# A change to a kernel

A Trainium2 kernel in raw Bass. Each change is traced through the code before it is run; then its result is given, and at the end why.

## The inputs

From the reference program:

~~~python
kernel_name = 'mk_rec_standalone_d1_rec_r8_1f0f46'
_drawn_inputs = setup_inputs
def setup_inputs(seed: int=0):
    np.random.seed(seed)
    _w = jnp.asarray
    def _rec_inputs():
        import jax
        import jax.numpy as jnp
        _rk = jax.random.key(seed)
        r_hist_items = -0.000161372 + 0.999968 * jax.random.normal(jax.random.fold_in(_rk, 1), (512, 200, 128), jnp.float32)
        r_hist_mask = jax.random.bernoulli(jax.random.fold_in(_rk, 2), 0.5013, (512, 200))
        r_hist_age_hours = jax.random.uniform(jax.random.fold_in(_rk, 3), (512, 200), jnp.float32, 0.0, 168)
        r_hist_popularity = jax.random.uniform(jax.random.fold_in(_rk, 4), (512, 200), jnp.float32, 0.0, 0.999999)
        return (r_hist_items, r_hist_mask, r_hist_age_hours, r_hist_popularity)
    r_hist_items, r_hist_mask, r_hist_age_hours, r_hist_popularity = _rec_inputs()
    def _L0_rec_setup():
        import jax, jax.numpy as jnp
        import numpy as np
        B, T, D = (512, 200, 128)
        K_SHORT = 5
        key = jax.random.key(seed)
        ks = jax.random.split(key, 8)
        hist_items = jax.random.normal(ks[0], (B, T, D), dtype=jnp.float32)
        hist_mask = jax.random.randint(ks[1], (B, T), 0, 2).astype(bool)
        hist_mask = hist_mask.at[:, 0].set(True)
        hist_age_hours = jax.random.uniform(ks[2], (B, T), dtype=jnp.float32) * 168.0
        hist_popularity = jax.random.uniform(ks[3], (B, T), dtype=jnp.float32)
        s = 1.0 / float(np.sqrt(D))
        Wq = jax.random.normal(ks[4], (D, D), dtype=jnp.float32) * s
        Wk = jax.random.normal(ks[5], (D, D), dtype=jnp.float32) * s
        Wv = jax.random.normal(ks[6], (D, D), dtype=jnp.float32) * s
        gate_w = jax.random.normal(ks[7], (1, 2), dtype=jnp.float32) * 0.5
        gate_b = jnp.zeros((1,), dtype=jnp.float32)
        ln_gamma = jnp.ones((D,), dtype=jnp.float32)
        ln_beta = jnp.zeros((D,), dtype=jnp.float32)
        decay_alpha = jnp.asarray(0.05, dtype=jnp.float32)
        return {'hist_items': hist_items, 'hist_mask': hist_mask, 'hist_age_hours': hist_age_hours, 'hist_popularity': hist_popularity, 'Wq': Wq, 'Wk': Wk, 'Wv': Wv, 'gate_w': gate_w, 'gate_b': gate_b, 'ln_gamma': ln_gamma, 'ln_beta': ln_beta, 'decay_alpha': decay_alpha}
    _L0_rec_all = _L0_rec_setup()
    _L0_rec_in = {k: v for k, v in _L0_rec_all.items() if k in ('Wq', 'Wk', 'Wv', 'gate_w', 'gate_b', 'ln_gamma', 'ln_beta', 'decay_alpha')}
    del _L0_rec_all
    return {'r_hist_items': r_hist_items, 'r_hist_mask': r_hist_mask, 'r_hist_age_hours': r_hist_age_hours, 'r_hist_popularity': r_hist_popularity, 'L0_rec_Wq': _L0_rec_in['Wq'], 'L0_rec_Wk': _L0_rec_in['Wk'], 'L0_rec_Wv': _L0_rec_in['Wv'], 'L0_rec_gate_w': _L0_rec_in['gate_w'], 'L0_rec_gate_b': _L0_rec_in['gate_b'], 'L0_rec_ln_gamma': _L0_rec_in['ln_gamma'], 'L0_rec_ln_beta': _L0_rec_in['ln_beta'], 'L0_rec_decay_alpha': _L0_rec_in['decay_alpha']}
def setup_inputs(seed=0):
    import zlib
    import numpy as np
    out = dict(_drawn_inputs(seed))
    spreads = {'L0_rec_ln_gamma': (1.0, 0.2), 'L0_rec_ln_beta': (0.0, 0.1)}
    factors = {'r_hist_popularity': 64.0, 'L0_rec_gate_w': 8.0}
    for name, (base, spread) in spreads.items():
        noise = np.random.default_rng([zlib.crc32(name.encode()), seed]).standard_normal(out[name].shape)
        drawn = base * np.exp(spread * noise) if base else spread * noise
        out[name] = jnp.asarray(drawn.astype(out[name].dtype))
    for name, factor in factors.items():
        out[name] = (out[name] * factor).astype(out[name].dtype)
    return out
~~~

## The kernel

This version passes the check below. Parts that the changes do not touch are left out, as marked.

~~~python
import concourse.bass as bass
from concourse import mybir
from concourse.alu_op_type import AluOpType as ALU
from contextlib import ExitStack
F32 = mybir.dt.float32
U8 = mybir.dt.uint8
I32 = mybir.dt.int32
U32 = mybir.dt.uint32
ACT = mybir.ActivationFunctionType
AX = mybir.AxisListType
NUSER, NITEM, D = 512, 200, 128
P = 128
LAST = 5
PU = 8
ROWS = NITEM // PU
TU = P // PU
NTILE = NUSER // TU
PAIR = 2
NPAIR = NTILE // PAIR
GP = 4
NGROUP = NPAIR // GP
SLOTS = 10
PROWS = PAIR * ROWS
CG = 4
LONE_ROW_AFTER = ROWS // 2 - CG
PUSERS = PAIR * TU
SLOTS_OF_GROUP = GP * PAIR
MEAN_AT = 2 * D
WX_BEHIND = 6
LAST_PAIR = NPAIR - 1
KEPT_AT, FIRST_KEPT = 6, 4
HALF = 12
HIDE_AT = 5
BIG, FLOOR, TINY = 3.0e38, -1.0e38, 1e-12
Q32 = 32
SCALE = float(D) ** -0.5
DOTS = 18
GPROD = ROWS - DOTS
GCHUNKS = ((0, 4), (4, GPROD))
POOL_IOTA = 6
POOL_CONSTANTS = 20
BLOCKS = P // Q32
GATE_STEP = 4
ST_AT = 2 * Q32
DVE_BANKS = 3
GROUP_ROWS = GP * PROWS
POOL_OWN = 3
def build(nc, items, mask, age, pop, Wq, Wk, Wv, gate_w, gate_b, gamma, beta, decay_alpha, out):
# ... lines 49 to 54 left out
    with ctx:
        def sb(name, shape, dt=F32):
            return ctx.enter_context(nc.sbuf_tensor(name, shape, dt))
        def bank(name):
            return ctx.enter_context(nc.psum_tensor(name, [P, 512], F32))
        def sem(name):
            return ctx.enter_context(nc.semaphore(name))
# ... lines 62 to 66 left out
        own = sb("own", [P, TU])
# ... lines 68 to 73 left out
        mask_f = sb("mask_f", [P, NTILE, ROWS])
# ... lines 75 to 91 left out
        mblk = sb("mblk", [P, 2, PAIR, ROWS, TU])
        pblk = sb("pblk", [P, 2, PAIR, ROWS, TU])
# ... lines 94 to 97 left out
        query = sb("query", [P, 2, PAIR, D])
        gprod = sb("gprod", [P, PAIR, GPROD * D])
# ... lines 100 to 104 left out
        ex = sb("ex", [P, PAIR, ROWS])
# ... lines 106 to 109 left out
        att_t = sb("att_t", [P, P])
# ... lines 111 to 117 left out
        ps_group = bank("ps_group")
        ps_fin = bank("ps_fin")
        hide_v, at = ps_dve[:, 0:GROUP_ROWS], GROUP_ROWS
# ... lines 121 to 141 left out
        mblk_ready = sem("mblk_ready")
        sum_done, sum_copied = sem("sum_done"), sem("sum_copied")
# ... lines 144 to 146 left out
        gprod_ready = sem("gprod_ready")
        dots_done, gsums_done = sem("dots_done"), sem("gsums_done")
        kept_ready, pmax_ready, pmax_turned = sem("kept_ready"), sem("pmax_ready"), sem("pmax_turned")
        numax_ready, nmax_ready = sem("numax_ready"), sem("nmax_ready")
        exp_done, pblk_ready = sem("exp_done"), sem("pblk_ready")
        wx_done, wx_copied, wx_folded = sem("wx_done"), sem("wx_copied"), sem("wx_folded")
        wsum_ready, den_done, rden_ready, scale_ready = (
            sem("wsum_ready"), sem("den_done"), sem("rden_ready"), sem("scale_ready"))
        att_t_ready, long_done = sem("att_t_ready"), sem("long_done")
        user_ready, bn_ready, mv_ready, var_ready = sem("user_ready"), sem("bn_ready"), sem("mv_ready"), sem("var_ready")
        rstd_ready, centred_ready, y_ready = sem("rstd_ready"), sem("centred_ready"), sem("y_ready")
# ... lines 158 to 160 left out
        def steps(step, last_step, first=0):
            for s in range(first, last_step + 1):
                step(s // GP, s % GP)
        def slots(slot, first=0):
            for n in range(first, NTILE + WX_BEHIND + 3):
                slot(n)
        def tile(n):
            return 0 <= n < NTILE
        def query_slot(n):
            return n if n < WX_BEHIND else n + 1
        def at(s, t):
            return (s * PAIR + t) % SLOTS
        def x_parts(n):
            return ((0, HALF), (HALF, ROWS)) if n == 0 else ((0, ROWS),)
        def x_wait(n, part):
            tiles = [m for m in range(n % SLOTS, n + 1, SLOTS) if len(x_parts(m)) > part]
            return (x_loaded if part == 0 else x_rest)[n % SLOTS], 16 * len(tiles)
        def has(s, back, n=NPAIR):
            return 0 <= s - back < n
        def sum_bank(s, t):
            return ps_acc[2 * (s * PAIR + t) % 3]
        def wx_bank(s, t):
            return ps_acc[(2 * (s * PAIR + t + WX_BEHIND) + 1) % 3]
        def mean_cols(s, t):
            return sum_bank(s, t)[:, MEAN_AT:MEAN_AT + TU]
        def rows(i, a, b):
            return x[:, i, a * D:b * D].rearrange("p (r d) -> p r d", d=D)
        @block.sync
        def _(sp):
            def store(q):
                sp.wait_ge(y_ready, q + 1)
                sp.dma_start(out[bass.ds(q * P, P), :], y[:, bass.ds(q, 1), :].rearrange("p q d -> p (q d)")
                             ).then_inc(y_stored, 16)
            def load(n):
                i = n % SLOTS
                if n >= SLOTS:
                    sp.wait_ge(wx_done, n - SLOTS + 1)
                for (a, b), loaded in zip(x_parts(n), (x_loaded, x_rest)):
                    sp.dma_start(x[:, i, a * D:b * D], items_t[n, :, a * D:b * D]).then_inc(loaded[i], 16)
            for j in range(BLOCKS // 2):
                sp.dma_start(mask_s[j * Q32:(j + 1) * Q32, :], mask_t[j, :, :]).then_inc(ld_mask_s, 16)
            load(0)
            for dst, src in ((wq, Wq), (wk, Wk)):
                sp.dma_start(dst[:, :], src).then_inc(ld_weights, 16)
            sp.dma_start(mask_u[:, :, :], mask_n).then_inc(ld_mask_u, 16)
            load(1)
            load(2)
            for j in range(BLOCKS):
                sp.dma_start(decay_s[j * Q32:(j + 1) * Q32, :], age_t[j, :, :]).then_inc(ld_age_s, 16)
            load(3)
            load(4)
            sp.dma_start(wv[:, :], Wv).then_inc(ld_wv, 16)
            load(5)
            sp.dma_start(gw[:, :], gate_w.broadcast_to([P, 2])).then_inc(ld_small, 16)
            sp.dma_start(gb[:, :], gate_b.unsqueeze(0).broadcast_to([P, 1])).then_inc(ld_small, 16)
            load(6)
            for dst, src in ((gam, gamma), (bet, beta)):
                sp.dma_start(dst[:, :], src.unsqueeze(0).broadcast_to([P, D])).then_inc(ld_norm, 16)
            for n in range(7, NTILE):
                load(n)
            for q in range(NGROUP):
                store(q)
            sp.wait_ge(y_stored, 16 * NGROUP)
        @block.gpsimd
        def _(pool):
            made = [0]
            def link(ins):
                made[0] += 1
                ins.then_inc(pool_setup, 1)
                pool.wait_ge(pool_setup, made[0])
            def select(ap, op, pattern, base, mult, fill):
                link(nc.gpsimd.affine_select(out=ap, in_=ap, compare_op=op, fill=fill, base=base,
                                             pattern=pattern, channel_multiplier=mult))
            def build_mblk(n):
                s, t = divmod(n, PAIR)
                if n >= 2 * PAIR:
                    pool.wait_ge(sum_done, n - 2 * PAIR + 1)
                nc.gpsimd.tensor_tensor(mblk[:, s % 2, t, :, :], own[:, :].unsqueeze(1).broadcast_to([P, ROWS, TU]),
                                        mask_f[:, n, :].unsqueeze(2).broadcast_to([P, ROWS, TU]), ALU.mult
                                        ).then_inc(mblk_ready, 1)
            def build_pblk(n):
                s, t = divmod(n, PAIR)
                pool.wait_ge(exp_done, n + 1)
                if n >= 2 * PAIR:
                    pool.wait_ge(wx_done, n - 2 * PAIR + 1)
                nc.gpsimd.tensor_tensor(pblk[:, s % 2, t, :, :], own[:, :].unsqueeze(1).broadcast_to([P, ROWS, TU]),
                                        ex[:, t, :].unsqueeze(2).broadcast_to([P, ROWS, TU]), ALU.mult
                                        ).then_inc(pblk_ready, 1)
            def products(n):
                s, t = divmod(n, PAIR)
                pool.wait_ge(query_ready, s * PAIR + t + 1)
                if has(s, 1):
                    pool.wait_ge(gsums_done, (s - 1) * PAIR + t + 1)
                r0 = DOTS
                for a, b in GCHUNKS:
                    nc.gpsimd.tensor_tensor(gprod[:, t, a * D:b * D].rearrange("p (r d) -> p r d", d=D),
                                            rows(at(s, t), r0 + a, r0 + b),
                                            query[:, s % 2, t, :].unsqueeze(1).broadcast_to([P, b - a, D]),
                                            ALU.mult).then_inc(gprod_ready, 1)
            def inverse_deviation(q):
                pool.wait_ge(var_ready, q + 1)
                nc.gpsimd.tensor_tensor(rstd[:, :], vare[:, :], half[:, :], ALU.pow).then_inc(rstd_ready, 1)
            link(nc.gpsimd.memset(own[:, :], 1.0))
            select(own[:, :], ALU.is_ge, [[-PU, TU]], 0, 1, 0.0)
            select(own[:, :], ALU.is_ge, [[PU, TU]], PU - 1, -1, 0.0)
            link(nc.gpsimd.tensor_copy(own_rows[:, :, :], own[:, :].unsqueeze(1).broadcast_to([P, CG * 2, TU])))
            link(nc.gpsimd.iota(user0[:, :], [[NITEM * P, NGROUP]], base=0, channel_multiplier=NITEM,
                                allow_small_or_imprecise_dtypes=True))
            link(nc.gpsimd.iota(pos[:, :, :], [[0, NGROUP], [1, LAST]], base=0, channel_multiplier=0,
                                allow_small_or_imprecise_dtypes=True))
            assert made[0] == POOL_IOTA
            link(nc.gpsimd.memset(fold[:, :], 0.0))
            for c in range(CG):
                select(fold[:, :], ALU.not_equal, [[-1, TU]], -32 * c, 1, 1.0)
            link(nc.gpsimd.memset(fold_odd[:, :], 0.0))
            for c in range(CG):
                select(fold_odd[:, :], ALU.not_equal, [[-1, TU]], -32 * c - TU, 1, 1.0)
            link(nc.gpsimd.memset(ident[:, :], 0.0))
            select(ident[:, :], ALU.not_equal, [[-1, P]], 0, 1, 1.0)
            link(nc.gpsimd.memset(ones[:, :], 1.0))
            link(nc.gpsimd.memset(half[:, :], -0.5))
            pool.wait_ge(mask_ready, 1)
            build_mblk(0)
            build_mblk(1)
            def gather(g):
                if has(g, 1):
                    pool.wait_ge(short_part, g * LAST)
                nc.gpsimd.tensor_copy(group_row[:, :], first_row[:, bass.ds(g, 1)]).then_inc(row_copied, 1)
                pool.wait_ge(row_copied, g + 1)
                pool.sem_inc(pool_passed, 1)
                nc.gpsimd.indirect_dma_start(
                    out=taken[:, :, :].rearrange("p i d -> p (i d)"), out_offset=None, in_=items_rows,
                    in_offset=bass.IndirectOffsetOnAxis(ap=group_row[:, :], axis=0)).then_inc(gathered, 16)
            def slot(n):
                g, i = divmod(n, SLOTS_OF_GROUP)
                if tile(n - WX_BEHIND + 1):
                    build_pblk(n - WX_BEHIND + 1)
                if i == 0 and has(g, 2, NGROUP):
                    inverse_deviation(g - 2)
                if tile(n + 2):
                    build_mblk(n + 2)
                if tile(n) and query_slot(n) == n:
                    products(n)
                if tile(n - 1) and query_slot(n - 1) == n:
                    products(n - 1)
                if i == 6 and g < NGROUP:
                    gather(g)
                if 1 <= n < 2 * NGROUP - 1:
                    gather_context(n + 1)
            def gather_context(j):
                q, (dst, src) = j // 2, ((pop_taken, pop_rows), (age_taken, age_rows))[j % 2]
                nc.gpsimd.indirect_dma_start(
                    out=dst[:, q, :], out_offset=None, in_=src,
                    in_offset=bass.IndirectOffsetOnAxis(ap=first_row[:, q:q + 1], axis=0)).then_inc(last_gathered, 16)
            pool.wait_ge(rows_ready, 1)
            gather_context(0)
            gather_context(1)
# ... lines 318 to 320 left out
        def _(pe):
            def sum_rows(dst, blk, s, t, col, loaded=()):
                for m in range(ROWS):
                    for a, part_loaded, count in loaded:
                        if a == m:
                            pe.wait_ge(part_loaded, count)
                    c = 32 * ((m + col) % CG)
                    ins = nc.tensor.matmul(dst[c:c + TU, 0:D], blk[:, s % 2, t, m, :], x[:, at(s, t), m * D:(m + 1) * D],
                                           start=(m < CG), stop=(m >= ROWS - CG))
                return ins
            def sum_row_pairs(dst, blk, s, t, col):
                for j in range(ROWS // 2):
                    c, m = 32 * ((j + col) % CG), 2 * j
                    nc.tensor.matmul(dst[c:c + 2 * TU, 0:2 * D], blk[:, s % 2, t, m:m + 2, :].rearrange("p r u -> p (r u)"),
                                     x[:, at(s, t), m * D:(m + 2) * D],
                                     start=(j < CG), stop=(j >= ROWS // 2 - CG and j != LONE_ROW_AFTER))
                c, m = 32 * ((LONE_ROW_AFTER + col) % CG), ROWS - 1
                return nc.tensor.matmul(dst[c:c + TU, 0:D], blk[:, s % 2, t, m, :], x[:, at(s, t), m * D:(m + 1) * D],
                                        start=False, stop=True)
            def make_mean(s, t):
                pe.wait_ge(sum_copied, s * PAIR + t + 1)
                nc.tensor.matmul(mean_cols(s, t), sums[:, t, :], fold[:, :], start=True, stop=True).then_inc(mean_done, 1)
            def make_query(s, t):
                pe.wait_ge(mean_copied, s * PAIR + t + 1)
                if not has(s, 1):
                    pe.wait_ge(wqk_ready, 1)
                if has(s, 1):
                    pe.wait_ge(dots_done, (s - 1) * PAIR + t + 1)
                nc.tensor.matmul(c_query[t], mean_p[:, t, :, :].rearrange("p u c -> p (u c)"), wqk[:, :],
                                 start=True, stop=True).then_inc(query_done, 1)
            def fold_pair(s):
                g, c = s // GP, PUSERS * (s % GP)
                if s % GP == 0:
                    if has(g, 1):
                        pe.wait_ge(att_t_ready, g)
                    else:
                        pe.wait_ge(wv_ready, 1)
                for t in range(PAIR):
                    pe.wait_ge(wx_copied, s * PAIR + t + 1)
                    users = ps_group[:, c + t * TU:c + (t + 1) * TU]
                    nc.tensor.matmul(users, wx[:, s % 2, t, 0:D], fold[:, :], start=True, stop=False)
                    ins = nc.tensor.matmul(users, wx[:, s % 2, t, D:2 * D], fold_odd[:, :], start=False, stop=True)
                ins.then_inc(wx_folded, 1)
            def masked_sums(n):
                s, t = divmod(n, PAIR)
                loaded = [(a, *x_wait(n, j)) for j, (a, b) in enumerate(x_parts(n))]
                pe.wait_ge(mblk_ready, n + 1)
                if n > WX_BEHIND + 1:
                    pe.wait_ge(wx_copied, n - WX_BEHIND - 1)
                sum_rows(sum_bank(s, t), mblk, s, t, 0, loaded).then_inc(sum_done, 1)
            def weighted_sums(n):
                s, t = divmod(n, PAIR)
                pe.wait_ge(pblk_ready, n + 1)
                if n > 2:
                    pe.wait_ge(wx_copied, n - 2)
                if tile(n + WX_BEHIND - 1):
                    pe.wait_ge(mean_copied, n + WX_BEHIND)
                sum_row_pairs(wx_bank(s, t), pblk, s, t, 1).then_inc(wx_done, 1)
            def sum_weights(g):
                pe.wait_ge(wsum_ready, g)
                if g == 1:
                    pe.wait_ge(gate_ready, 1)
                nc.tensor.matmul(ps_fin[:, 0:1], wsum_blk[:, :, :].rearrange("p t u -> p (t u)"), ones[:, :],
                                 start=True, stop=True).then_inc(den_done, 1)
            def make_long(g):
                pe.wait_ge(att_t_ready, g)
                nc.tensor.matmul(ps_fin[:, 256:384], att_t[:, :], wv_t[:, :], start=True, stop=True).then_inc(long_done, 1)
            def slot(n):
                g, i = divmod(n, SLOTS_OF_GROUP)
                w = n - WX_BEHIND
                if tile(n):
                    masked_sums(n)
                if n == 0:
                    pe.wait_ge(ld_weights, 32)
                    nc.tensor.matmul(ps_group[:, 0:D], wq[:, :], wk[:, :], start=True, stop=True).then_inc(wqk_done, 1)
                if i == 5 and g == NGROUP:
                    sum_weights(g)
                if tile(w):
                    weighted_sums(w)
                if tile(n - 1) and query_slot(n - 1) == n:
                    make_query(*divmod(n - 1, PAIR))
                if tile(n):
                    make_mean(*divmod(n, PAIR))
                if tile(n) and query_slot(n) == n:
                    make_query(*divmod(n, PAIR))
                if tile(w - 1) and w % PAIR == 0:
                    fold_pair(w // PAIR - 1)
                if i == 4 and 0 < g < NGROUP:
                    sum_weights(g)
                if i == 7 and 0 < g:
                    make_long(g)
                if n == 5:
                    pe.wait_ge(ld_wv, 16)
                    nc.tensor.transpose(ps_group[:, 0:D], wv[:, :], ident[:, :]).then_inc(wv_turned, 1)
            pe.wait_ge(pool_setup, POOL_CONSTANTS)
            pe.wait_ge(cnt_ready, 1)
            nc.tensor.matmul(ps_fin[:, 0:NTILE], own_rows[:, :, :].rearrange("p c u -> p (c u)"), cnt_p[:, :],
                             start=True, stop=True).then_inc(cnt_spread, 1)
            pe.wait_ge(dve_setup, DVE_BANKS)
            slots(slot)
        @block.scalar
        def _(act):
            def sum_products(n, a, b):
                s, t = divmod(n, PAIR)
                if a == 0 and has(s, 2):
                    act.wait_ge(kept_ready, s - 1)
                act.wait_ge(gprod_ready, (s * PAIR + t) * len(GCHUNKS) + (1 if b <= GCHUNKS[0][1] else 2))
                for r in range(a, b):
                    src = gprod[:, t, r * D:(r + 1) * D]
                    ins = nc.scalar.activation(src, src, ACT.Copy,
                                               accum_out=score[:, s % 2, t, DOTS + r:DOTS + r + 1])
                if b == GPROD:
                    ins.then_inc(gsums_done, 1)
            def copy_sums(n):
                s, t = divmod(n, PAIR)
                act.wait_ge(sum_done, s * PAIR + t + 1)
                if has(s, 1):
                    act.wait_ge(mean_done, (s - 1) * PAIR + t + 1)
                nc.scalar.activation(sums[:, t, :], sum_bank(s, t)[:, 0:D], ACT.Copy,
                                     scale=rcnt_rows[:, bass.ds(s * PAIR + t, 1)]).then_inc(sum_copied, 1)
            def copy_weighted(n):
                s, t = divmod(n, PAIR)
                if has(s, 2):
                    act.wait_ge(wx_folded, s - 1)
                act.wait_ge(wx_done, s * PAIR + t + 1)
                nc.scalar.activation(wx[:, s % 2, t, :], wx_bank(s, t)[:, 0:2 * D], ACT.Copy).then_inc(wx_copied, 1)
            def copy_mean(n):
                s, t = divmod(n, PAIR)
                act.wait_ge(mean_done, s * PAIR + t + 1)
                nc.scalar.activation(mean_p[:, t, :, :], mean_cols(s, t).unsqueeze(2).broadcast_to([P, TU, PU]), ACT.Copy
                                     ).then_inc(mean_copied, 1)
            def copy_query(n):
                s, t = divmod(n, PAIR)
                act.wait_ge(query_done, s * PAIR + t + 1)
                if has(s, 2):
                    act.wait_ge(gprod_ready, ((s - 2) * PAIR + t + 1) * len(GCHUNKS))
                nc.scalar.activation(query[:, s % 2, t, :], c_query[t], ACT.Copy).then_inc(query_ready, 1)
            def exponential(n):
                s, t = divmod(n, PAIR)
                act.wait_ge(nmax_ready, s + 1 + (t if s == LAST_PAIR else 0))
                if has(s, 1):
                    act.wait_ge(pblk_ready, (s - 1) * PAIR + t + 1)
                if s % GP == 0 and has(s, 1) and t == 0:
                    act.wait_ge(wsum_ready, s // GP)
                i = (s % GP) * PAIR + t
                nc.scalar.activation(ex[:, t, :], kept[:, t, 0:ROWS], ACT.Exp, bias=nmax_p[:, t:t + 1],
                                     accum_out=wsum[:, i:i + 1]).then_inc(exp_done, 1)
            def log_decay():
                act.wait_ge(alpha_ready, 1)
                act.wait_ge(ld_age_s, 16 * BLOCKS)
                nc.scalar.activation(decay_s[:, :], decay_s[:, :], ACT.Exp, scale=soft[:, 5:6]).then_inc(decay_exp, 1)
                act.wait_ge(decay_exp, 1)
                act.wait_ge(tiny_ready, 1)
                nc.scalar.activation(decay_s[:, :], decay_s[:, :], ACT.Ln, bias=tiny[:, :]).then_inc(decay_ln, 1)
            def exp_gate():
                act.wait_ge(gate_in, 1)
                nc.scalar.activation(st_v[:, 10:12, :], st_v[:, 8:10, :], ACT.Exp).then_inc(gate_exp, 1)
            def lead_slot(n):
                copy_sums(n)
                if tile(n - 1):
                    sum_products(n - 1, 0, 2)
                copy_mean(n)
                if tile(n - 1):
                    sum_products(n - 1, 2, GCHUNKS[0][1])
                copy_query(n)
                if tile(n - 1):
                    sum_products(n - 1, GCHUNKS[0][1], GPROD)
                if n == 2:
                    log_decay()
            def slot(n):
                w = n - WX_BEHIND
                if n < WX_BEHIND:
                    lead_slot(n)
                else:
                    if tile(n - 1) and query_slot(n - 1) == n:
                        copy_mean(n - 1)
                    if tile(n - 2) and query_slot(n - 2) == n - 1:
                        sum_products(n - 2, 0, 2)
                    elif n == WX_BEHIND + 1:
                        sum_products(n - 2, 0, 2)
                    if tile(n):
                        copy_sums(n)
                    if n > WX_BEHIND and tile(n - 2):
                        sum_products(n - 2, 2, GPROD)
                    if tile(n - 1) and query_slot(n - 1) == n:
                        copy_query(n - 1)
                    if n == PAIR * GATE_STEP + 2:
                        exp_gate()
                if n % PAIR == 0 and n >= 2 * PAIR and n < NTILE + 1:
                    exponential(n - 2 * PAIR)
                    exponential(n - 2 * PAIR + 1)
                if n == NTILE + 1:
                    exponential(NTILE - 2)
                if n == NTILE + 3:
                    exponential(NTILE - 1)
                if tile(w):
                    copy_weighted(w)
            for j in range(BLOCKS // 2, BLOCKS):
                act.dma_start(mask_s[j * Q32:(j + 1) * Q32, :], mask_t[j, :, :]).then_inc(ld_mask_s, 16)
            act.dma_start(da[:, :], decay_alpha.unsqueeze(0).broadcast_to([P, 1])).then_inc(ld_alpha, 16)
            nc.scalar.preload_act_table_set("natural_log_exp_and_others")
            act.wait_ge(sp_exp_in, 1)
            nc.scalar.activation(soft[:, 1:2], soft[:, 0:1], ACT.Exp).then_inc(sp_exp, 1)
            act.wait_ge(sp_ln_in, 1)
            nc.scalar.activation(soft[:, 3:4], soft[:, 2:3], ACT.Ln).then_inc(sp_ln, 1)
            act.wait_ge(rcnt_rows_ready, 1)
            slots(slot)
        @block.vector
        def _(dve):
            made = [0]
            def link(ins):
                made[0] += 1
                ins.then_inc(dve_setup, 1)
                dve.wait_ge(dve_setup, made[0])
            V = nc.vector
            CNT, LOW, FIRST, DEN, RDEN, SPOP, T0, Z, ZNEG, ZABS, EZNEG, EZABS, GATE = (st_v[:, n, :] for n in range(13))
            RDEN_S, SAGE, T1, Z_S, GDIV = (st[:, n, :] for n in range(5))
            def setup_mask():
                dve.wait_ge(ld_mask_s, 16 * BLOCKS)
                link(V.tensor_copy(hide_s[:, :], mask_s[:, :]))
                V.transpose(mask_f[:, :, :].rearrange("p g r -> p r g"),
                            hide_s[:, :].rearrange("p (q r) -> p r q", r=ROWS)).then_inc(mask_ready, 1)
            def setup_counts():
                dve.wait_ge(mask_ready, 1)
                V.tensor_reduce(cnt_p[:, :], mask_f[:, :, :], AX.X, ALU.add).then_inc(cnt_ready, 1)
            def setup_hidden():
                link(V.tensor_scalar(hide_s[:, :], hide_s[:, :], -1.0, BIG, ALU.add, ALU.mult))
            def setup_inverse_counts():
                dve.wait_ge(cnt_spread, 1)
                link(V.tensor_scalar(cnt_rows[:, :], ps_fin[:, 0:NTILE], 1e-6, None, ALU.add))
                V.reciprocal(rcnt_rows[:, :], cnt_rows[:, :]).then_inc(rcnt_rows_ready, 1)
            def setup_first_rows():
                dve.wait_ge(ld_mask_u, 16)
                link(V.tensor_reduce(CNT, mask_u[:, :, :], AX.X, ALU.add))
                link(V.tensor_scalar(CNT, CNT, 1.0, None, ALU.max))
                link(V.tensor_scalar(LOW, CNT, -float(LAST), None, ALU.add))
                link(V.tensor_scalar(FIRST, LOW, 0.0, None, ALU.max))
                dve.wait_ge(pool_setup, POOL_IOTA)
                V.tensor_tensor(first_row[:, :], FIRST, user0[:, :], ALU.add).then_inc(rows_ready, 1)
            def setup_wqk():
                dve.wait_ge(wqk_done, 1)
                V.tensor_scalar(wqk[:, :], ps_group[:, 0:D], SCALE, None, ALU.mult).then_inc(wqk_ready, 1)
            def setup_wv():
                dve.wait_ge(wv_turned, 1)
                V.tensor_copy(wv_t[:, :], ps_group[:, 0:D]).then_inc(wv_ready, 1)
            def setup_alpha():
                dve.wait_ge(ld_alpha, 16)
                V.scalar_tensor_tensor(out=soft[:, 0:1], in0=da[:, :], scalar=-1.0, in1=da[:, :],
                                       op0=ALU.mult, op1=ALU.min).then_inc(sp_exp_in, 1)
                dve.wait_ge(sp_exp, 1)
                V.tensor_scalar(soft[:, 2:3], soft[:, 1:2], 1.0, None, ALU.add).then_inc(sp_ln_in, 1)
                dve.wait_ge(sp_ln, 1)
                link(V.scalar_tensor_tensor(out=soft[:, 4:5], in0=da[:, :], scalar=0.0, in1=soft[:, 3:4],
                                            op0=ALU.max, op1=ALU.add))
                V.tensor_scalar(soft[:, 5:6], soft[:, 4:5], 1e-6, -1.0, ALU.add, ALU.mult).then_inc(alpha_ready, 1)
            def setup_hide():
                dve.wait_ge(decay_ln, 1)
                link(V.tensor_tensor(hide_s[:, :], hide_s[:, :], decay_s[:, :], ALU.add))
                link(V.transpose(hide[:, :].rearrange("p (g r) -> p r g", r=ROWS),
                                 hide_s[:, :].rearrange("p (q r) -> p r q", r=ROWS)))
            def setup_valid():
                link(V.tensor_scalar(DEN, CNT, float(LAST), None, ALU.min))
                link(V.reciprocal(RDEN, DEN))
                link(V.reciprocal(RDEN_S, DEN))
                link(V.tensor_tensor(pos[:, :, :], pos[:, :, :], FIRST.unsqueeze(2).broadcast_to([P, NGROUP, LAST]), ALU.add))
                link(V.tensor_tensor(valid_v, pos[:, :, :], CNT.unsqueeze(2).broadcast_to([P, NGROUP, LAST]), ALU.is_lt))
# ... lines 587 to 601 left out
            def setup_last_weights():
                dve.wait_ge(gate_exp, 1)
                link(V.tensor_scalar(T0, EZABS, 1.0, None, ALU.add))
                link(V.reciprocal(T1, T0))
                link(V.tensor_tensor(GATE, EZNEG, T1, ALU.mult))
                link(V.tensor_scalar(stay_[:, :], GATE, -1.0, 1.0, ALU.mult, ALU.add))
                link(V.tensor_tensor(GDIV, GATE, RDEN_S, ALU.mult))
                V.tensor_tensor(lw[:, :, :], valid_v, GDIV.unsqueeze(2).broadcast_to([P, NGROUP, LAST]),
                                ALU.mult).then_inc(gate_ready, 1)
                dve.wait_ge(gate_ready, 1)
            def short_term(g, i):
                w = lw[:, bass.ds(g, 1), i]
                if i == 0:
                    dve.wait_ge(gathered, g * 16 + 16)
                    ins = V.tensor_scalar(short_v, taken[:, i, :], w, None, ALU.mult)
                else:
                    dve.wait_ge(short_part, g * LAST + i)
                    ins = V.scalar_tensor_tensor(out=short_v if i < LAST - 1 else short[:, :], in0=taken[:, i, :], scalar=w,
                                                 in1=short_v, op0=ALU.mult, op1=ALU.add)
                ins.then_inc(short_part, 1)
            def group_hide(g):
                link(V.tensor_copy(hide_v, hide[:, g * GROUP_ROWS:(g + 1) * GROUP_ROWS]))
            def part(s, t):
                return (slice(0, PAIR), s + 1) if t is None else (slice(t, t + 1), s + 1 + t)
            def mask_scores(s, k, t=None):
                tiles, n = part(s, t)
                dve.wait_ge(gsums_done, s * PAIR + tiles.stop)
                dve.wait_ge(dots_done, s * PAIR + tiles.stop)
                if has(s, 1) and tiles.start == 0:
                    dve.wait_ge(exp_done, s * PAIR)
                V.tensor_tensor(kept[:, tiles, 0:ROWS], score[:, k % 2, tiles, :],
                                hide_v[:, (k % GP) * PROWS:(k % GP + 1) * PROWS].rearrange("p (t r) -> p t r", t=PAIR)[:, tiles, :],
                                ALU.add).then_inc(kept_ready, 1)
            def partition_max(s, t=None):
                tiles, n = part(s, t)
                dve.wait_ge(kept_ready, n)
                V.tensor_reduce(pmax[:, tiles], kept[:, tiles, :], AX.X, ALU.max
                                ).then_inc(pmax_ready, 1)
            def turn_max(s, t=None):
                tiles, n = part(s, t)
                dve.wait_ge(pmax_ready, n)
                V.transpose(pmax_t[:, :], pmax[:, :]).then_inc(pmax_turned, 1)
            def user_max(s, t=None):
                tiles, n = part(s, t)
                dve.wait_ge(pmax_turned, n)
                V.tensor_reduce(numax[:, :], pmax_t[:, :].rearrange("p (u c) -> p u c", c=PU), AX.X, ALU.max, negate=True
                                ).then_inc(numax_ready, 1)
            def turn_user_max(s, t=None):
                tiles, n = part(s, t)
                dve.wait_ge(numax_ready, n)
                if t == 1:
                    dve.wait_ge(exp_done, s * PAIR + 1)
                V.transpose(nmax_p[:, :].rearrange("p (u c) -> p u c", c=PU),
                            numax[:, :].unsqueeze(2).broadcast_to([P, Q32 // PU, PU])).then_inc(nmax_ready, 1)
            def user_maxima(s, k, i, t):
                if i == 0:
                    mask_scores(s, k, t)
                if i == 2:
                    partition_max(s, t)
                if i == 4:
                    turn_max(s, t)
                if i == 6:
                    user_max(s, t)
                if i == 8:
                    turn_user_max(s, t)
            def lay_out_sums(s):
                dve.wait_ge(exp_done, (s - 1) * PAIR)
                V.tensor_tensor(wsum_blk[:, :, :], own_v.unsqueeze(1).broadcast_to([P, GP * PAIR, TU]),
                                wsum[:, :].unsqueeze(2).broadcast_to([P, GP * PAIR, TU]), ALU.mult
                                ).then_inc(wsum_ready, 1)
            def dots(s, k, t, a, b):
                if a == 0:
                    dve.wait_ge(query_ready, s * PAIR + t + 1)
                for r in range(a, b):
                    ins = V.scalar_tensor_tensor(out=junk_v[:, t, r, :], in0=x[:, at(s, t), r * D:(r + 1) * D],
                                                 scalar=1.0, in1=c_query[t], op0=ALU.mult, op1=ALU.mult,
                                                 accum_out=score[:, k % 2, t, r:r + 1])
                if a < b == DOTS:
                    ins.then_inc(dots_done, 1)
            def finish_scales(g):
                dve.wait_ge(den_done, g)
                V.reciprocal(rden_v, ps_fin[:, 0:1]).then_inc(rden_ready, 1)
                dve.wait_ge(rden_ready, g)
                V.tensor_tensor(long_scale[:, :], rden_v, stay_[:, bass.ds(g - 1, 1)], ALU.mult
                                ).then_inc(scale_ready, 1)
            def finish_att(g):
                dve.wait_ge(wx_folded, g * GP)
                V.tensor_copy(att_t[:, :], ps_group[:, 0:P]).then_inc(att_t_ready, 1)
            def finish_user(g):
                dve.wait_ge(long_done, g)
                dve.wait_ge(short_part, g * LAST)
                dve.wait_ge(scale_ready, g)
                V.scalar_tensor_tensor(out=user_v, in0=ps_fin[:, 256:384], scalar=long_scale[:, :],
                                       in1=short[:, :], op0=ALU.mult, op1=ALU.add).then_inc(user_ready, 1)
            def finish_stats(g):
                dve.wait_ge(user_ready, g)
                V.bn_stats(bn[:, :], user_v).then_inc(bn_ready, 1)
            def finish_moments(g):
                dve.wait_ge(bn_ready, g)
                dve.sem_inc(dve_passed, 1)
                V.bn_aggr(mv[:, :], bn[:, :]).then_inc(mv_ready, 1)
            def finish_variance(g):
                dve.wait_ge(mv_ready, g)
                V.tensor_scalar(vare[:, :], mv[:, 1:2], 1e-5, None, ALU.add).then_inc(var_ready, 1)
            def finish_centre(g):
                dve.wait_ge(mv_ready, g)
                V.scalar_tensor_tensor(out=user_v, in0=user_v, scalar=mv[:, 0:1], in1=gam[:, :],
                                       op0=ALU.subtract, op1=ALU.mult).then_inc(centred_ready, 1)
            def finish_scale(g):
                dve.wait_ge(rstd_ready, g)
                dve.wait_ge(centred_ready, g)
                V.scalar_tensor_tensor(out=y[:, bass.ds(g - 1, 1), :].rearrange("p q d -> p (q d)"), in0=user_v,
                                       scalar=rstd[:, :], in1=bet[:, :], op0=ALU.mult, op1=ALU.add
                                       ).then_inc(y_ready, 1)
            def step(g, k):
                s = g * GP + k
                fin = has(g, 1, NGROUP)
                for i in range(DOTS):
                    if i == 4 and k == 3 and fin:
                        finish_att(g)
                    if i == 1 and k == 0 and has(g, 2, NGROUP):
                        finish_scale(g - 1)
                    if i == DOTS - 2 and k == 1 and fin and has(s, 0):
                        lay_out_sums(s)
                    if 2 < i < 3 + LAST and k == 2 and fin and has(s, 0):
                        short_term(g - 1, i - 3)
                    if s - 1 == LAST_PAIR:
                        user_maxima(s - 1, k - 1, i - FIRST_KEPT, 0)
                    if has(s, 1):
                        dots(s - 1, k - 1, 1, i, i + 1)
                if s == 3:
# ... lines 733 to 781 left out
def kernel(**inputs):
# ... lines 783 to 789 left out
    for name in names:
        a = _np.ascontiguousarray(inputs[name])
        arrays[f"in_{name}_dram"] = a
        args.append(nc.dram_tensor(f"in_{name}_dram", a.shape, mybir.dt.from_np(a.dtype), kind="ExternalInput").ap())
    out = nc.dram_tensor("out_dram", (NUSER, D), F32, kind="ExternalOutput").ap()
# ... lines 795 to 798 left out
~~~

## The check

Each version is built for the chip and then run in the instruction-level simulator with its race detector on. The run must end, and the outputs must be finite and agree with the reference within bounds. A version can fail by a data race, a semaphore race, a deadlock, NaN or inf, wrong values, a read of memory that it has not written, or a refusal by the build. The simulator fills memory that was never written with NaN and refuses most reads of bytes that still belong to an earlier tile.

## Change 1, to the kernel above

~~~diff
--- before.py
+++ after.py
@@ -27,6 +27,7 @@
 SLOTS_OF_GROUP = GP * PAIR
 MEAN_AT = 2 * D
 WX_BEHIND = 6
+LEAD = 4
 LAST_PAIR = NPAIR - 1
 KEPT_AT, FIRST_KEPT = 6, 4
 HALF = 12
@@ -34,9 +35,8 @@
 BIG, FLOOR, TINY = 3.0e38, -1.0e38, 1e-12
 Q32 = 32
 SCALE = float(D) ** -0.5
-DOTS = 18
+DOTS = 17
 GPROD = ROWS - DOTS
-GCHUNKS = ((0, 4), (4, GPROD))
 POOL_IOTA = 6
 POOL_CONSTANTS = 20
 BLOCKS = P // Q32
@@ -167,7 +167,11 @@
         def tile(n):
             return 0 <= n < NTILE
         def query_slot(n):
-            return n if n < WX_BEHIND else n + 1
+            return n if n < LEAD else n + 1
+        def masked_blocks(n):
+            return n + 1 if n < PAIR else n // PAIR + PAIR
+        def weighted_blocks(n):
+            return n // PAIR + 1 if n < NTILE - 1 else NPAIR + 1
         def at(s, t):
             return (s * PAIR + t) % SLOTS
         def x_parts(n):
@@ -231,32 +235,31 @@
             def select(ap, op, pattern, base, mult, fill):
                 link(nc.gpsimd.affine_select(out=ap, in_=ap, compare_op=op, fill=fill, base=base,
                                              pattern=pattern, channel_multiplier=mult))
-            def build_mblk(n):
+            def build_mblk(n, tiles=PAIR):
                 s, t = divmod(n, PAIR)
                 if n >= 2 * PAIR:
-                    pool.wait_ge(sum_done, n - 2 * PAIR + 1)
-                nc.gpsimd.tensor_tensor(mblk[:, s % 2, t, :, :], own[:, :].unsqueeze(1).broadcast_to([P, ROWS, TU]),
-                                        mask_f[:, n, :].unsqueeze(2).broadcast_to([P, ROWS, TU]), ALU.mult
-                                        ).then_inc(mblk_ready, 1)
-            def build_pblk(n):
-                s, t = divmod(n, PAIR)
-                pool.wait_ge(exp_done, n + 1)
+                    pool.wait_ge(sum_done, n - 2 * PAIR + tiles)
+                nc.gpsimd.tensor_tensor(mblk[:, s % 2, t:t + tiles, :, :].rearrange("p t r u -> p (t r) u"),
+                                        own[:, :].unsqueeze(1).broadcast_to([P, tiles * ROWS, TU]),
+                                        mask_f[:, n:n + tiles, :].rearrange("p t r -> p (t r)").unsqueeze(2).broadcast_to(
+                                            [P, tiles * ROWS, TU]), ALU.mult).then_inc(mblk_ready, 1)
+            def build_pblk(n, tiles=PAIR):
+                s, t = divmod(n, PAIR)
+                pool.wait_ge(exp_done, n + tiles)
                 if n >= 2 * PAIR:
-                    pool.wait_ge(wx_done, n - 2 * PAIR + 1)
-                nc.gpsimd.tensor_tensor(pblk[:, s % 2, t, :, :], own[:, :].unsqueeze(1).broadcast_to([P, ROWS, TU]),
-                                        ex[:, t, :].unsqueeze(2).broadcast_to([P, ROWS, TU]), ALU.mult
-                                        ).then_inc(pblk_ready, 1)
+                    pool.wait_ge(wx_done, n - 2 * PAIR + tiles)
+                nc.gpsimd.tensor_tensor(pblk[:, s % 2, t:t + tiles, :, :].rearrange("p t r u -> p (t r) u"),
+                                        own[:, :].unsqueeze(1).broadcast_to([P, tiles * ROWS, TU]),
+                                        ex[:, t:t + tiles, :].rearrange("p t r -> p (t r)").unsqueeze(2).broadcast_to(
+                                            [P, tiles * ROWS, TU]), ALU.mult).then_inc(pblk_ready, 1)
             def products(n):
                 s, t = divmod(n, PAIR)
                 pool.wait_ge(query_ready, s * PAIR + t + 1)
                 if has(s, 1):
                     pool.wait_ge(gsums_done, (s - 1) * PAIR + t + 1)
-                r0 = DOTS
-                for a, b in GCHUNKS:
-                    nc.gpsimd.tensor_tensor(gprod[:, t, a * D:b * D].rearrange("p (r d) -> p r d", d=D),
-                                            rows(at(s, t), r0 + a, r0 + b),
-                                            query[:, s % 2, t, :].unsqueeze(1).broadcast_to([P, b - a, D]),
-                                            ALU.mult).then_inc(gprod_ready, 1)
+                nc.gpsimd.tensor_tensor(gprod[:, t, :].rearrange("p (r d) -> p r d", d=D), rows(at(s, t), DOTS, ROWS),
+                                        query[:, s % 2, t, :].unsqueeze(1).broadcast_to([P, GPROD, D]),
+                                        ALU.mult).then_inc(gprod_ready, 1)
             def inverse_deviation(q):
                 pool.wait_ge(var_ready, q + 1)
                 nc.gpsimd.tensor_tensor(rstd[:, :], vare[:, :], half[:, :], ALU.pow).then_inc(rstd_ready, 1)
@@ -280,8 +283,8 @@
             link(nc.gpsimd.memset(ones[:, :], 1.0))
             link(nc.gpsimd.memset(half[:, :], -0.5))
             pool.wait_ge(mask_ready, 1)
-            build_mblk(0)
-            build_mblk(1)
+            build_mblk(0, 1)
+            build_mblk(1, 1)
             def gather(g):
                 if has(g, 1):
                     pool.wait_ge(short_part, g * LAST)
@@ -293,11 +296,14 @@
                     in_offset=bass.IndirectOffsetOnAxis(ap=group_row[:, :], axis=0)).then_inc(gathered, 16)
             def slot(n):
                 g, i = divmod(n, SLOTS_OF_GROUP)
-                if tile(n - WX_BEHIND + 1):
-                    build_pblk(n - WX_BEHIND + 1)
+                w = n - WX_BEHIND + 1
+                if tile(w) and w // PAIR == LAST_PAIR:
+                    build_pblk(w, 1)
+                elif tile(w) and w % PAIR == 0:
+                    build_pblk(w)
                 if i == 0 and has(g, 2, NGROUP):
                     inverse_deviation(g - 2)
-                if tile(n + 2):
+                if tile(n + 2) and n % PAIR == 0:
                     build_mblk(n + 2)
                 if tile(n) and query_slot(n) == n:
                     products(n)
@@ -364,13 +370,13 @@
             def masked_sums(n):
                 s, t = divmod(n, PAIR)
                 loaded = [(a, *x_wait(n, j)) for j, (a, b) in enumerate(x_parts(n))]
-                pe.wait_ge(mblk_ready, n + 1)
+                pe.wait_ge(mblk_ready, masked_blocks(n))
                 if n > WX_BEHIND + 1:
                     pe.wait_ge(wx_copied, n - WX_BEHIND - 1)
                 sum_rows(sum_bank(s, t), mblk, s, t, 0, loaded).then_inc(sum_done, 1)
             def weighted_sums(n):
                 s, t = divmod(n, PAIR)
-                pe.wait_ge(pblk_ready, n + 1)
+                pe.wait_ge(pblk_ready, weighted_blocks(n))
                 if n > 2:
                     pe.wait_ge(wx_copied, n - 2)
                 if tile(n + WX_BEHIND - 1):
@@ -395,9 +401,12 @@
                     nc.tensor.matmul(ps_group[:, 0:D], wq[:, :], wk[:, :], start=True, stop=True).then_inc(wqk_done, 1)
                 if i == 5 and g == NGROUP:
                     sum_weights(g)
+                early = n < WX_BEHIND + LEAD
+                if early and tile(n - 1) and query_slot(n - 1) == n:
+                    make_query(*divmod(n - 1, PAIR))
                 if tile(w):
                     weighted_sums(w)
-                if tile(n - 1) and query_slot(n - 1) == n:
+                if not early and tile(n - 1) and query_slot(n - 1) == n:
                     make_query(*divmod(n - 1, PAIR))
                 if tile(n):
                     make_mean(*divmod(n, PAIR))
@@ -422,9 +431,10 @@
         def _(act):
             def sum_products(n, a, b):
                 s, t = divmod(n, PAIR)
-                if a == 0 and has(s, 2):
-                    act.wait_ge(kept_ready, s - 1)
-                act.wait_ge(gprod_ready, (s * PAIR + t) * len(GCHUNKS) + (1 if b <= GCHUNKS[0][1] else 2))
+                if a == 0:
+                    if has(s, 2):
+                        act.wait_ge(kept_ready, s - 1)
+                    act.wait_ge(gprod_ready, s * PAIR + t + 1)
                 for r in range(a, b):
                     src = gprod[:, t, r * D:(r + 1) * D]
                     ins = nc.scalar.activation(src, src, ACT.Copy,
@@ -453,13 +463,13 @@
                 s, t = divmod(n, PAIR)
                 act.wait_ge(query_done, s * PAIR + t + 1)
                 if has(s, 2):
-                    act.wait_ge(gprod_ready, ((s - 2) * PAIR + t + 1) * len(GCHUNKS))
+                    act.wait_ge(gprod_ready, (s - 2) * PAIR + t + 1)
                 nc.scalar.activation(query[:, s % 2, t, :], c_query[t], ACT.Copy).then_inc(query_ready, 1)
             def exponential(n):
                 s, t = divmod(n, PAIR)
                 act.wait_ge(nmax_ready, s + 1 + (t if s == LAST_PAIR else 0))
                 if has(s, 1):
-                    act.wait_ge(pblk_ready, (s - 1) * PAIR + t + 1)
+                    act.wait_ge(pblk_ready, weighted_blocks((s - 1) * PAIR + t))
                 if s % GP == 0 and has(s, 1) and t == 0:
                     act.wait_ge(wsum_ready, s // GP)
                 i = (s % GP) * PAIR + t
@@ -475,37 +485,36 @@
             def exp_gate():
                 act.wait_ge(gate_in, 1)
                 nc.scalar.activation(st_v[:, 10:12, :], st_v[:, 8:10, :], ACT.Exp).then_inc(gate_exp, 1)
+            def copy_att(g):
+                act.wait_ge(wx_folded, g * GP)
+                nc.scalar.activation(att_t[:, :], ps_group[:, 0:P], ACT.Copy).then_inc(att_t_ready, 1)
             def lead_slot(n):
                 copy_sums(n)
-                if tile(n - 1):
-                    sum_products(n - 1, 0, 2)
                 copy_mean(n)
-                if tile(n - 1):
-                    sum_products(n - 1, 2, GCHUNKS[0][1])
                 copy_query(n)
                 if tile(n - 1):
-                    sum_products(n - 1, GCHUNKS[0][1], GPROD)
-                if n == 2:
+                    sum_products(n - 1, 0, GPROD)
+                if n == 1:
                     log_decay()
             def slot(n):
                 w = n - WX_BEHIND
-                if n < WX_BEHIND:
+                if n < LEAD:
                     lead_slot(n)
                 else:
                     if tile(n - 1) and query_slot(n - 1) == n:
                         copy_mean(n - 1)
-                    if tile(n - 2) and query_slot(n - 2) == n - 1:
-                        sum_products(n - 2, 0, 2)
-                    elif n == WX_BEHIND + 1:
+                    if n > LEAD and tile(n - 2):
                         sum_products(n - 2, 0, 2)
                     if tile(n):
                         copy_sums(n)
-                    if n > WX_BEHIND and tile(n - 2):
+                    if n > LEAD and tile(n - 2):
                         sum_products(n - 2, 2, GPROD)
                     if tile(n - 1) and query_slot(n - 1) == n:
                         copy_query(n - 1)
                     if n == PAIR * GATE_STEP + 2:
                         exp_gate()
+                if n >= SLOTS_OF_GROUP and n % SLOTS_OF_GROUP == SLOTS_OF_GROUP - 1:
+                    copy_att(n // SLOTS_OF_GROUP)
                 if n % PAIR == 0 and n >= 2 * PAIR and n < NTILE + 1:
                     exponential(n - 2 * PAIR)
                     exponential(n - 2 * PAIR + 1)
@@ -684,9 +693,6 @@
                 dve.wait_ge(rden_ready, g)
                 V.tensor_tensor(long_scale[:, :], rden_v, stay_[:, bass.ds(g - 1, 1)], ALU.mult
                                 ).then_inc(scale_ready, 1)
-            def finish_att(g):
-                dve.wait_ge(wx_folded, g * GP)
-                V.tensor_copy(att_t[:, :], ps_group[:, 0:P]).then_inc(att_t_ready, 1)
             def finish_user(g):
                 dve.wait_ge(long_done, g)
                 dve.wait_ge(short_part, g * LAST)
@@ -717,8 +723,6 @@
                 s = g * GP + k
                 fin = has(g, 1, NGROUP)
                 for i in range(DOTS):
-                    if i == 4 and k == 3 and fin:
-                        finish_att(g)
                     if i == 1 and k == 0 and has(g, 2, NGROUP):
                         finish_scale(g - 1)
                     if i == DOTS - 2 and k == 1 and fin and has(s, 0):
~~~

### Trace

1. Hunks in order.
 - Constants: `LEAD = 4`, `DOTS` 18 to 17 (so `GPROD` 7 to 8), `GCHUNKS` gone.
 - Helpers: `query_slot` switches at 4; `masked_blocks` and `weighted_blocks` are new counts.
 - Pool: `build_mblk`/`build_pblk` cover a pair per instruction; `products` is one instruction with one `gprod_ready`.
 - Pool calls: two single mblk builds, then pairs; pblk in pairs except the last pair.
 - PE: `masked_sums`/`weighted_sums` take the new counts; `make_query` precedes `weighted_sums` while n < 10.
 - ACT: new `gprod_ready` and `pblk_ready` counts; `log_decay` at slot 1; shorter lead; `copy_att` takes over `att_t` from `ps_group`.
 - DVE: `finish_att` and its call are removed.

2. Do the mblk counts match? Builds 0 and 1 give `mblk_ready` 1 and 2. Pool slot 0 builds tiles 2,3 for count 3; slot 2 builds 4,5 for 4. `masked_blocks` gives 1, 2, 3, 3, 4, ..., and 17 for n = 31; the total is 2 + 15 = 17. For overwriting, `build_mblk(4)` waits `sum_done` 4-4+2 = 2, which covers both old tiles 0 and 1. The merged view `p (t r) u` is regular: t steps 400 elements = 25 rows of 16. The mask slice merges 2 x 25 contiguous elements. Everything is SBUF, legal for GpSimd. Closed.

3. Do the pblk counts match? Pool slot 5 builds tiles 0,1 after `exp_done` 2, given in ACT slot 4; PE uses tile 0 in slot 6 with count 1. Pair 2,3 is built in slot 7. Pair 14 gives count 15; tile 30 (slot 35) gives 16 and tile 31 (slot 36) gives 17. `weighted_blocks(30)` = 16 and `weighted_blocks(31)` = 17. Tile 30 waits `wx_done` 27, the reader of old tile 26. `exponential(2)` waits `pblk_ready` 1, so `ex` is not overwritten early; `exponential(31)` waits `weighted_blocks(29)` = 15. Closed.

4. Is every product chunk summed once, and after its write? `lead_slot` 1 to 3 sum tiles 0 to 2. ACT slot 4 sums none because `n > LEAD` is false. Slot 5 sums tile 3, and slot 33 sums tile 31. Every `sum_products(n, 2, GPROD)` follows a call with a = 0, which waits `gprod_ready` n+1. `gsums_done` is incremented at b = 8, once per tile. `products(5)` waits `gsums_done` 4, given in ACT slot 5. `copy_query(n)` waits `gprod_ready` n-3, so the query buffer has been read. Score columns 0..16 come from DVE and 17..24 from ACT, 25 in all.

5. Can the shorter lead stall? Tile 4's query is made in PE slot 5, copied in ACT slot 5, and used by Pool slot 5. Pool slot 5 first needs `exp_done` 2 from ACT slot 4, where `exponential(0)` needs `nmax_ready` 1. That needs `gsums_done` 2 and `dots_done` 2, both obtainable from queries of lead slots 0 and 1. Would DVE first need tile 4's query? The normal `user_maxima` call is in left-out lines of `step`. However, the printed last-pair call runs pair s-1 in step s; one step after pair 0 uses queries up to tile 2, copied in ACT slot 2. No printed cycle appears.

6. Does the early `make_query` close a cycle? PE slot 6 makes tile 5's query: `mean_copied` 6 comes at the head of ACT slot 6, and `dots_done` 4 needs only tile 3's query. `weighted_sums(0)` wants the same `mean_copied` 6. At slot 9, tile 8 needs `dots_done` 7; its ancestors need pblk and wx counts from earlier slots, not weighted tile 3. Closed on the printed lines.

7. Are the accumulator banks still safe? `masked_sums(7)` uses bank 14 % 3 = 2, that of sum 4. There is no `wx_copied` wait at n = 7, but `make_query(4)` in slot 5 already waited `mean_copied` 5. At n = 6, bank 0 held sum 3, whose mean was awaited in slot 3. Weighted tile 0 uses bank 13 % 3 = 1, that of sum 5, after `mean_copied` 6. From n = 8 on the `wx_copied` wait covers the bank.

8. `log_decay` at slot 1 needs `alpha_ready`. ACT finishes `sp_ln` before any slot, and after `sp_ln` DVE's `setup_alpha` only runs DVE instructions. The age loads sit on SP before any slot-reuse wait. `tiny_ready` is set in left-out lines, so its place is not established.

9. Is `copy_att` counted and ordered? It runs at ACT slots 15, 23, 31, 39; `slots` ends at n = 40. Slot 15 waits `wx_folded` 4, from `fold_pair(3)` in PE slot 14, whose copies were ACT slots 12 and 13. `fold_pair(4)` in PE slot 16 waits `att_t_ready` 1, so it cannot overwrite `ps_group` under the read. Slot 39 waits 16, from PE slot 38. `make_long(g)` waits `att_t_ready` g in slot 8g+7. Overwriting `att_t` for g = 2 waits `wx_folded` 8, issued after `make_long(1)`; the Trainium skill's TensorE page states that matmuls complete in program order. ACT reading PSUM fp32 and writing SBUF is legal.

10. What did DVE's `att_t_ready` also order? `make_long` writes `ps_fin[:, 256:384]`; DVE reads that in `finish_user(g - 1)` and column 0 in `finish_scales(g)`. For the former, `sum_weights(g)` waits `wsum_ready` g. The printed mid-group `lay_out_sums` is at k = 1, and `finish_scale(g-1)` at k = 0 needs the preceding user's result, so the old read is finished.

11. For `finish_scales(g)` there is no direct wait in `make_long(g)`. The bytes differ but the bank is shared, and the Trainium skill's PSUM page says a read and a write of one bank × quadrant at once collide. In mid groups, `make_query(14)` in slot 15 waits `dots_done` 13, which falls in step 6; whether `finish_scales(1)` precedes that is in left-out lines. For g = 4, `den_done` comes in slot 37 and `make_long(4)` in slot 39. Between them lie tile 31's weighted matmuls, its copy, two folds and `copy_att`, while the read is one column after `den_done`. That is long separation, not a proof by semaphore; this stays open.

12. `DOTS` 17 makes `DOTS - 2` = 15, and indices 4 + 8 and 6 + 8 remain below 17. `gprod` grows by 1 KiB per partition, a small growth.

13. The counts, overwrites and queue orders close. The riskiest new access is `copy_att` reading `ps_group`, closed by `act.wait_ge(wx_folded, g * GP)` and PE's `att_t_ready` wait. The lost DVE order on the `ps_fin` bank is the main remaining risk, a possible conflict rather than a certain one. The forecast is a pass, with a race as the alternative.

Verdict before the run: it passes the check (chance of passing: 66 in 100).

### Result

The version failed with a data race.

~~~text
PsumBankConflict: PSUM bank conflict (core 0): PE WRITE(ps_fin) and the earlier DVE READ(ps_fin) both use PSUM bank 7, partitions 0-31, and nothing orders them: the earlier instruction is DVE instruction #730 and engine PE is only synchronized with DVE instructions through #727.
Prior Instruction I-3886 : DVE Reciprocal wait:S[den_done]>=4 out=[dt.float32@ps_dve_set+472:[[512, 128], [1, 1]]] in=[dt.float32@ps_fin_set:[[512, 128], [1, 1]]]  update:S[rden_ready]++1
Current Instruction I-2104 :  PE Matmult wait:S[att_t_ready]>=4 out=[dt.float32@ps_fin_set+256:[[512, 128], [1, 128]]] in=[dt.float32@wv_t_set:[[128, 128], [1, 128]], dt.float32@att_t_set:[[128, 128], [1, 128]]] start_tensor_calc=True stop_tensor_calc=True tile_size=(128, 128) tile_position=(0, 0)  update:S[long_done]++1
~~~

## Trying a fix

Step 11 left this open: `make_long(4)` writes `ps_fin` in bank 7, while the `Reciprocal` of `finish_scales(4)`, DVE #730, is unordered; PE knows DVE through #727. `rden_ready` counts exactly that read, so `make_long` must wait for g of it, in every group.

~~~diff
--- before.py
+++ after.py
@@ -391,4 +391,5 @@
             def make_long(g):
                 pe.wait_ge(att_t_ready, g)
+                pe.wait_ge(rden_ready, g)
                 nc.tensor.matmul(ps_fin[:, 256:384], att_t[:, :], wv_t[:, :], start=True, stop=True).then_inc(long_done, 1)
             def slot(n):
~~~

The increment of `rden_ready` sits on the flagged read, and read g + 1 needs `den_done` from a later `sum_weights`, so the count is exact. `sum_weights(g)` precedes `make_long(g)` in PE order, so no cycle shows. The call of `finish_scales` is left out; were it behind dots of tile 8g + 7, PE would deadlock, which is unlikely. Another lost DVE order may still surface. Chance of passing: 84 in 100.

The patched version passed the check.

The run confirms that `pe.wait_ge(rden_ready, g)` cures the fault; the patched version was not run on a chip. It keeps the whole change. The words "must wait for g of it, in every group" claim too much: the message names group 4 alone, so the need for the wait in groups 1 to 3 is not shown, and the order can also be made elsewhere. The forecast's "which is unlikely" guessed at the left-out call of `finish_scales`; the run shows no deadlock. The same wait in `copy_att` before its activation would also supply the order, through `att_t_ready`; that variant was not run.

## Why change 1 failed

The rule is the check's and the Trainium skill's PSUM page's: two engines may not use one bank × quadrant at once, even in disjoint columns. Before the change DVE itself raised `att_t_ready`. That version passed, and of PE's waits after slot 37's `sum_weights(4)` only this one was on DVE, so it covered the reciprocal too, although the call position of `finish_scales` is not printed. On a chip an overlap would raise `PSUM_COLLISION`, and the colliding read could return wrong data. How often they would overlap was not measured.

The trace in hindsight. Step 11 reached the exact pair and group, then set it down as "long separation, not a proof by semaphore"; step 13 ranked it "a possible conflict rather than a certain one" and forecast a pass. The assumption was that intervening PE and ACT work could stand in for order, although the check fails on accesses that nothing orders.

The printed code could settle it. No printed PE line of the failing version waits `rden_ready`; the patched version adds that wait. The final sum needs all 32 exponentials, so the maxima behind tile 31's `pblk_ready` come before `wsum_ready` 4 and cannot order the later reciprocal. After slot 37's `sum_weights(4)` the PE waits are `pblk_ready`, `wx_copied` and `att_t_ready`, raised by Pool and ACT, and neither has by then waited on anything that DVE raises after that read. The `dots_done` wait that step 11 found for slot 15 has no counterpart in slot 39, since the last query is made in slot 32.

The counts of step 9 hold.

To carry over. When a semaphore's increment moves to another engine, list every access of the old engine that its waiters were ordered after, including reads of other columns in a PSUM bank the waiter writes. Such an access is a conflict for the check if it is left with no semaphore path to a later access by the waiter and the two share a PSUM bank × quadrant, or share bytes that one of them writes, however much work lies between.
